# A change to a kernel

A Trainium2 kernel in raw Bass. Each change is traced through the code before it is run; then its result is given, and at the end why.

## The inputs

From the reference program:

~~~python
kernel_name = 'mk_gnn_resnorm_d4_gnn_r16_e42ae9'
~~~

The reference program's inputs, by name, type and shape:

~~~text
x: float32 [6250, 128]
src: int32 [100000]
dst: int32 [100000]
edge_attr_4: float32 [100000, 4]
edge_attr_8: float32 [100000, 8]
node_vec1: float32 [6250, 1]
L0_gnn_w_lin1_s: float32 [32, 32]
L0_gnn_w_lin1_v: float32 [32, 32]
L0_gnn_fc_w1: float32 [8, 64]
L0_gnn_fc_w2: float32 [64, 128]
L0_gnn_w_lin2_s: float32 [64, 32]
L0_gnn_w_lin2_v: float32 [64, 32]
L1_gnn_W0: float32 [128, 256]
L1_gnn_b0: float32 [256]
L1_gnn_W1: float32 [256, 256]
L1_gnn_b1: float32 [256]
L1_gnn_W2: float32 [256, 256]
L1_gnn_b2: float32 [256]
L1_gnn_W3: float32 [256, 128]
L1_gnn_b3: float32 [128]
L1_gnn_a0: float32 [1]
L1_gnn_a1: float32 [1]
L1_gnn_a2: float32 [1]
L1_gnn_g0: float32 [256]
L1_gnn_beta0: float32 [256]
L1_gnn_g1: float32 [256]
L1_gnn_beta1: float32 [256]
L1_gnn_g2: float32 [256]
L1_gnn_beta2: float32 [256]
L2_gnn_W_self: float32 [128, 128]
L2_gnn_b_self: float32 [128]
L2_gnn_W_neigh: float32 [128, 128]
L2_gnn_b_neigh: float32 [128]
L3_gnn_W_src: float32 [128, 128]
L3_gnn_W_dst: float32 [128, 128]
L3_gnn_att_src: float32 [2, 64]
L3_gnn_att_dst: float32 [2, 64]
L3_gnn_bias: float32 [128]
L3_gnn_prelu_w: float32 [128]
~~~

## The kernel

This version passes the check below. Parts that the changes do not touch are left out, as marked.

~~~python
import numpy as np
import concourse.bass as bass
from concourse import mybir
from contextlib import ExitStack
F32 = mybir.dt.float32
I32 = mybir.dt.int32
F16 = mybir.dt.float16
U32 = mybir.dt.uint32
ALU = mybir.AluOpType
ACT = mybir.ActivationFunctionType
AX = mybir.AxisListType
P = 128
N = 6250
E = 100000
D = 128
HID = 256
MUL = 32
# ... lines 18 to 23 left out
G8 = 8
NG = -(-TC // G8)
RING = 4
NCH = NG * G8
AG = 104
ACH = AG * G8
FILLED = {NCH: TC, ACH: E // P + NT}
assert ACH >= TC + NT
# ... lines 32 to 34 left out
assert NT * P >= LEFT * P
# ... lines 36 to 55 left out
VALUE, HOT = 112, 6
NODES = 7
RANKED_AT, SRC_AT, NODES_FROM = 12, 64, 52
RANKED_BEHIND = 6
SHELF = 4
WEIGHTS_BEHIND = 4
# ... lines 62 to 67 stand in the diff
SLOPE = 0.2
class Count:
    def __init__(self, sem):
        self.sem, self.n = sem, 0
class Steps:
    def __init__(self, eng, count):
        self.eng, self.c, self.turn, self.per, self.k = eng, count, None, 0, 0
    def loop(self, turn, per):
        self.turn, self.per, self.k = turn, per, 0
    def end(self, turns):
        assert self.k == self.per, (self.k, self.per)
# ... lines 79 to 89 left out
    def wait(self, but=0):
        self.eng.wait_ge(self.c.sem, self.reached() - but)
class Chip:
    def __init__(self, nc, ctx):
        self.nc, self.ctx = nc, ctx
        sb = self.sb
        self.ps = ctx.enter_context(nc.psum_tensor("ps", [P, 8, 512], F32))
# ... lines 97 to 108 left out
        wide = {"dst": ACH, "src": NCH}
# ... lines 110 to 119 left out
        self.hot = sb("hot", [P, 2, G8, P])
        self.pay = sb("pay", [P, 2, G8, PW])
        self.iota_c = self.hot[0:64, 0, :, :].rearrange("p j n -> p (j n)")[:, 0:NCH]
        sem = self.sem
        self.ready = sem("constants_ready")
        self.held = sem("held")
# ... lines 126 to 140 left out
    def sb(self, name, shape, dt=F32):
        return self.ctx.enter_context(self.nc.sbuf_tensor(name, shape, dt))
    def sem(self, name):
        return Count(self.ctx.enter_context(self.nc.semaphore(name)))
    def hold(self, eng, count, value):
        eng.wait_ge(count.sem, value)
        eng.sem_inc(self.held.sem, 1)
# ... lines 148 to 150 left out
    st = Steps(pool, c.pool)
# ... lines 152 to 167 left out
    st = Steps(dve, c.dve)
# ... lines 169 to 175 left out
    for of in s.reset.values():
# ... lines 177 to 179 left out
    for n, of in s.reset.items():
# ... lines 181 to 183 left out
    st = Steps(dve, c.dve)
# ... lines 185 to 194 left out
    st = Steps(dve, c.dve)
# ... lines 196 to 200 left out
    st = Steps(dve, c.dve)
# ... lines 202 to 207 left out
    st = Steps(dve, c.dve)
# ... lines 209 to 225 left out
    st = Steps(dve, c.dve)
# ... lines 227 to 230 left out
def scan_src(c, s, dve):
# ... lines 232 to 234 left out
    st = Steps(dve, c.dve)
# ... lines 236 to 239 left out
    def masked(b):
        st(dve.scalar_tensor_tensor(in_halves(masks[b % 3]), in_halves(s.pair), float(b), s.value, ALU.is_equal, ALU.mult))
# ... lines 242 to 261 left out
    st(dve.tensor_tensor(s.mask, s.mask, s.run, ALU.subtract)).wait()
# ... lines 263 to 265 left out
    st = Steps(dve, c.dve)
    sums = c.ps[:, banks[0], :]
    cols, full, ones_ = s.cols[k], s.nch, c.ones[0:NB, :]
    count, exc_f, exc_r, rank, f, r, start, end = s.col_i, *(cols[0:NB, i:i + 1] for i in range(7))
# ... lines 270 to 294 left out
def locate(c, s, dve, cut):
    t, n = DCUTS[cut], DCUTS[cut + 1] - DCUTS[cut]
    st = Steps(dve, c.dve)
    bins, base, wide = sort_rows(c, SORT)
    halves = lambda ap: ap.rearrange("p (a e) -> p a e", a=2)
    hot = c.ps[:, HOT:HOT + 2, 0:NB // 2 * n]
# ... lines 301 to 311 left out
    past, step, place = small(8)[:, 0:n], small(9)[:, 0:n], small(10)[:, 0:n]
# ... lines 313 to 316 left out
    st(dve.tensor_tensor(as_bins(halves(two_)), as_bins(hot), in_banks(columns(s.dst_both)), ALU.mult)).wait(but=1)
    st(dve.tensor_tensor(run, run, columns(base), ALU.add)).wait(but=1)
    st(dve.tensor_reduce(both, by_column(two_), AX.X, ALU.add)).wait(but=1)
    st(dve.tensor_tensor(halves(one_), halves(run_), hot, ALU.mult)).wait(but=1)
    st(dve.tensor_copy(both_i, both)).wait(but=1)
    st(dve.tensor_reduce(low, by_column(one_), AX.X, ALU.add)).wait(but=1)
# ... lines 323 to 328 left out
    st(dve.scalar_tensor_tensor(step, past, 0.0, step, ALU.is_lt, ALU.mult)).wait()
    dve.tensor_tensor(s.pos_i[:, t:t + n], place, step, ALU.add).then_inc(s.located.sem, 1)
# ... lines 331 to 333 left out
def positions(c, s, dve, cut):
    t, n = CUT[cut], CUT[cut + 1] - CUT[cut]
    pos = s.pos["src"]
    st = Steps(dve, c.dve)
    area = lambda i: s.tab[:, i * MAXCUT * NB:i * MAXCUT * NB + n * NB].rearrange("p (t b) -> p t b", b=NB)
    small = lambda i, of=1: s.tab[:, 3 * MAXCUT * NB + i * MAXCUT:3 * MAXCUT * NB + (i + of) * MAXCUT]
    hot, one_, two_ = area(0), area(1), area(2)
# ... lines 341 to 346 left out
    step, place = small(8)[:, 0:n], small(9)[:, 0:n]
# ... lines 348 to 350 left out
    st(dve.tensor_tensor(one_, hot, each(base), ALU.mult)).wait(but=1)
    st(dve.tensor_reduce(both, two_, AX.X, ALU.add)).wait(but=1)
    st(dve.tensor_reduce(low, one_, AX.X, ALU.add)).wait(but=1)
# ... lines 354 to 360 left out
    st(dve.scalar_tensor_tensor(step, past, 0.0, step, ALU.is_lt, ALU.mult)).wait()
# ... lines 362 to 364 left out
    exc_f, exc_r, rank, f, r, start, end = (cols[0:NB, i:i + 1] for i in range(7))
    st = Steps(dve, c.dve)
# ... lines 367 to 397 left out
def ranked_pe(c, s, pe, k, turn, banks):
# ... lines 399 to 403 left out
    half = NCH // 2
    for i, bank in enumerate((banks[3], banks[0])):
        last = pe.matmul(c.ps[0:1, bank, 0:half], c.own[0:NB, 0:1], s.past[0:NB, i * half:(i + 1) * half],
                         start=True, stop=True)
# ... lines 408 to 412 left out
    st = Steps(dve, c.dve)
# ... lines 414 to 419 left out
def in_slot(r, per, total=NG):
    return len(range(r, total, per))
def after(i, h, by=1, per=2, total=NG):
# ... lines 423 to 426 left out
def at(q, per, start, n):
    if isinstance(q, int):
        return slice(q * per + start, q * per + start + n)
    return bass.ds(q * per + start, n)
def scale_fc(c, s, dve):
    st = Steps(dve, c.dve)
# ... lines 433 to 436 left out
def ready_weights(c, s, dve):
    v, st = c.nc.vector, Steps(dve, c.dve)
# ... lines 439 to 443 left out
    of = heads(s.wg[:, 0:D + HEADS])
# ... lines 445 to 451 left out
    for i, a in enumerate((0, 1, 1)):
        to = s.attw[:, a, MUL:D].rearrange("p (u i) -> p i u", i=3)[:, i, :]
# ... lines 454 to 462 left out
def place_edges(c, A, s, table):
# ... lines 464 to 471 left out
    width = lambda q, b: min(512, size(q) * P - 512 * b)
# ... lines 473 to 478 left out
    with nc.Block() as block:
        @block.sync
        def _(sp):
# ... lines 482 to 520 left out
        def _(pe):
# ... lines 522 to 566 left out
        def _(dve):
# ... lines 568 to 592 left out
        def _(act):
# ... lines 594 to 600 left out
            def payload(q):
# ... lines 602 to 606 left out
                for b in range(2):
# ... lines 608 to 610 left out
                    to = pay[:, 4 * b:4 * b + k, 0:P].rearrange("p j (a t u) -> p j a t u", a=2, t=2)
# ... lines 612 to 616 left out
            def node(k):
                if k < NB:
                    act.wait_ge(m.turned.sem, m.turned.n + k + 1)
                    nc.scalar.activation(s.ut4[:, k % 4, 0:P], node_turned, ACT.Copy).then_inc(m.back.sem, 1)
# ... lines 621 to 644 left out
        def _(pool):
# ... lines 646 to 676 left out
def keep_src(c, s):
    nc = c.nc
    with nc.Block() as block:
        @block.vector
        def _(dve):
# ... lines 682 to 686 left out
        def _(pool):
# ... lines 688 to 690 left out
    st = Steps(dve, c.dve)
# ... lines 692 to 704 left out
    st = Steps(dve, c.dve)
# ... lines 706 to 709 left out
    v, st = c.nc.vector, Steps(dve, c.dve)
# ... lines 711 to 728 left out
def load_bins(c, eng, k, q):
    _, vals = c.nc.values_load_multi_w_load_instructions(
# ... lines 731 to 734 left out
def lay_places(c, act, bank=PLACES):
    act.activation(c.ps[:, bank, 0:P], c.iota[:, :], ACT.Copy).then_inc(c.places_laid.sem, 1)
def wait_places(c, dve):
    dve.wait_ge(c.places_laid.sem, c.places_laid.n + 1)
def one_hot(c, h, places):
    c.nc.vector.tensor_tensor(c.hot[:, h, :, :], c.ps[:, PLACES, 0:P].unsqueeze(1).broadcast_to([P, G8, P]),
                              places.broadcast_to([P, G8, P]), ALU.is_equal).then_inc(c.hot_ready.sem, 1)
def add_item(c, dve, i, bin_, width, product):
# ... lines 743 to 745 left out
    to = c.acc[:, bass.ds(bin_, 1), 0:width]
    c.nc.vector.tensor_tensor(to, to, product, ALU.add).then_inc(c.added.sem, 1)
def left_hot(c, s, dve, k, of, loaded=0):
# ... lines 749 to 762 left out
def left_add(c, dve, order, k, width, ahead):
# ... lines 764 to 767 left out
    to = c.acc[:, order(k), 0:width]
    c.nc.vector.tensor_tensor(to, to, c.ps[:, i % ahead:i % ahead + 1, 0:width], ALU.add).then_inc(c.added.sem, 1)
# ... lines 770 to 785 left out
def stash(c, s, sp, h, rows):
    half_group = G8 // 2
    to = tiles(s.stash[h * half_group * P:(h + 1) * half_group * P, 0:rows.shape[2]], half_group, 0)
    sp.dma_start(to, rows).then_inc(c.stashed[h % (2 * RING)].sem, 16)
# ... lines 790 to 795 left out
def end_pass(c, per, size, chunks=NCH, items=NCH + NT):
# ... lines 797 to 802 left out
def messages(c, s, table, layer):
# ... lines 804 to 815 left out
    with nc.Block() as block:
        @block.sync
        def _(sp):
            def load(i, r):
# ... lines 820 to 824 left out
                sp.dma_start(s.pay4[:, r, :, :], rows3[:, at(q, G8, 0, G8), :]).then_inc(m.pay[r].sem, 16)
# ... lines 826 to 849 left out
        def _(act):
            def indices(i, r):
                q = RING * i + r
                act.wait_ge(m.pay[r].sem, i * 16 + (m.pay[r].n + 16))
                nc.scalar.activation(c.idx["dst"][:, at(q, G8, 0, G8)], s.pay4[:, r, :, SRC],
                                     ACT.Copy).then_inc(c.idx_ready.sem, 1)
                nc.scalar.activation(c.lo["dst"][:, at(q, G8, 0, G8)], s.pay4[:, r, :, LO],
                                     ACT.Copy).then_inc(m.kept.sem, 1)
            def scaled(i, r):
                q = RING * i + r
                act.wait_ge(m.pay[r].sem, i * 16 + (m.pay[r].n + 16))
                for j in range(G8):
# ... lines 862 to 871 left out
                    if j % 4 == 3:
                        last.then_inc(m.scaled.sem, 1)
# ... lines 874 to 884 left out
        def _(pool):
# ... lines 886 to 890 left out
            pool.wait_ge(m.scaled.sem, m.scaled.n + 2 * NG)
# ... lines 892 to 896 left out
        def _(dve):
            def hot(i, r):
                q = RING * i + r
                dve.wait_ge(m.pay[r].sem, i * 16 + (m.pay[r].n + 16))
                if q >= 2:
                    dve.wait_ge(c.mm.sem, c.mm.n + done((q - 1) * G8))
                places = s.pay4[:, r, :, LO:LO + 1]
                if q < LEFT_GROUPS:
                    places = s.hidden[:, q % 2, :].unsqueeze(2)
                    nc.vector.tensor_tensor(places, s.pay4[:, r, :, LO:LO + 1],
                                            c.outside[:, q * G8:(q + 1) * G8].unsqueeze(2), ALU.add).then_inc(m.masked.sem, 1)
                    dve.wait_ge(m.masked.sem, m.masked.n + q + 1)
                one_hot(c, r % 2, places)
            def products(i, r, b, step):
# ... lines 911 to 914 left out
                if step == 0:
# ... lines 916 to 923 left out
                    dve.wait_ge(m.scaled.sem, q * 2 + (m.scaled.n + b + 1))
# ... lines 925 to 969 left out
        def _(pe):
# ... lines 971 to 1000 left out
def gather(c, pool, k, table, to, ready, size=G8, per=RING, chunks=NCH):
# ... lines 1002 to 1010 left out
def row_of(c, s, r, j, used):
# ... lines 1012 to 1015 left out
    more = c.pay[:, :, :, :].rearrange("p h j w -> p (h j w)") if r == 2 else \
# ... lines 1017 to 1019 left out
def rows_of_half(c, s, h, used):
# ... lines 1021 to 1026 left out
    more = c.pay[:, :, :, :].rearrange("p h j w -> p (h j w)") if r == 2 else \
# ... lines 1028 to 1031 left out
    return ENDS.index(e) if e in ENDS else None
# ... lines 1033 to 1044 left out
class ConvLayer:
# ... lines 1046 to 1072 left out
    def act(self, act, t):
        c, s, m, width = self.c, self.s, self.s.m, self.parts * P
# ... lines 1075 to 1082 left out
        if k is not None:
# ... lines 1084 to 1086 left out
            act.activation(s.layer_t[:, k % 2, 0:width], c.ps[:, 6, 0:width], ACT.Copy).then_inc(m.back.sem, 1)
# ... lines 1088 to 1092 left out
        if k is not None:
# ... lines 1094 to 1096 left out
            to = s.layer_power[k % 2]
            act.activation(to, s.layer_u[:, k % 4, :], ACT.Relu, scale=-1.0).then_inc(m.cut.sem, 1)
            act.wait_ge(m.cut.sem, m.cut.n + k + 1)
            act.activation(to, to, ACT.Exp, scale=-1.0).then_inc(m.powered.sem, 1)
        k = self.due(t, "scale")
        if k is not None:
            b = self.act_order(k)
            act.wait_ge(m.joined.sem, m.joined.n + k + 1)
            act.activation(flat2(c.acc[:, b, 0:HID]), s.layer_u[:, k % 4, :], ACT.Identity,
                           scale=c.dinv[:, b], bias=s.ndinv[:, b]).then_inc(m.part.sem, 1)
    def dve(self, dve, t):
# ... lines 1108 to 1110 left out
        if k is not None:
            dve.wait_ge(m.multiplied.sem, m.multiplied.n + k + 1)
            dve.tensor_tensor(u(k), c.ps[:, 7, 0:HID], s.b[l][:, :], ALU.add).then_inc(m.taken.sem, 1)
# ... lines 1114 to 1140 left out
    def sp(self, sp):
        c, m = self.c, self.s.m
        for a in range(2):
            sp.dma_start(tiles(self.table, NB, HID)[:, NT:NB, a * D:(a + 1) * D], c.x[:, NT:NB, :]).then_inc(c.store.sem, 16)
    def store(self, sp, k):
# ... lines 1146 to 1148 left out
        sp.wait_ge(m.part.sem, m.part.n + k + 1)
        sp.dma_start(tiles(self.table, NB, HID)[:, b, :], c.acc[:, b, 0:HID]).then_inc(c.store.sem, 16)
# ... lines 1151 to 1158 left out
class MessageLayer:
    behind = dict(stage=10, turn=12, back=20, multiply=22, measure=24, gather=25, root=35, invert=37, shift=38, normal=50,
                  store=52)
    after = 60
# ... lines 1163 to 1191 left out
    def act(self, act, t):
        c, s, m = self.c, self.s, self.s.m
        k = self.due(t, "stage")
        if k is not None:
# ... lines 1196 to 1199 left out
            act.activation(self.sums[:, k % 2, 0:AU], flat2(c.acc[:, self.act_order(k), 0:AU]),
                           ACT.Copy).then_inc(m.staged.sem, 1)
        k = self.due(t, "back")
        if k is not None:
            act.wait_ge(m.turned.sem, m.turned.n + k + 1)
            act.activation(s.layer_t[:, k % 2, :], c.ps[:, 2, 0:HID], ACT.Copy).then_inc(m.back.sem, 1)
# ... lines 1206 to 1211 left out
        if k is not None:
# ... lines 1213 to 1219 left out
            act.activation(flat2(c.acc[:, b, 0:D]), flat2(c.x[:, b, :]), ACT.Copy,
                           scale=s.nt[:, k, 1:2]).then_inc(m.part.sem, 1)
# ... lines 1222 to 1247 left out
    def store(self, sp, t):
        c, m = self.c, self.s.m
        k = self.due(t, "store")
        if k is not None:
            self.sp_order.load(k)
            b = self.sp_order(k)
            sp.wait_ge(m.part.sem, m.part.n + k + 1)
# ... lines 1255 to 1261 left out
class ResidualLayer:
# ... lines 1263 to 1290 left out
    def act(self, act, t):
        c, s, m = self.c, self.s, self.s.m
        k = self.due(t, "stage")
        if k is not None:
# ... lines 1295 to 1297 left out
            if k >= 4:
                act.wait_ge(m.part.sem, m.part.n + k - 3)
# ... lines 1300 to 1305 left out
        if k is not None:
# ... lines 1307 to 1309 left out
            act.activation(s.layer_t[:, k % 2, :], c.ps[:, 6, 0:HID], ACT.Copy).then_inc(m.back.sem, 1)
# ... lines 1311 to 1314 left out
    def dve(self, dve, t):
# ... lines 1316 to 1336 left out
        if k is not None:
            dve.wait_ge(m.inverted.sem, m.inverted.n + k + 1)
            dve.tensor_scalar(c.x[:, self.dve_order(k), :], w(k).unsqueeze(1), c.mv[:, k, 0:1], c.rstd[:, k:k + 1],
                              ALU.subtract, ALU.mult).then_inc(m.part.sem, 1)
# ... lines 1341 to 1343 left out
    def store(self, sp, k):
# ... lines 1345 to 1347 left out
        sp.wait_ge(m.part.sem, m.part.n + k + 1)
# ... lines 1349 to 1356 left out
class MeanLayer:
# ... lines 1358 to 1364 left out
        free = s.ex2[0]
# ... lines 1366 to 1371 left out
    def pe(self, pe, t):
# ... lines 1373 to 1397 left out
        if k is not None:
            pe.wait_ge(m.part.sem, m.part.n + k + 1)
# ... lines 1400 to 1402 left out
    def act(self, act, t):
# ... lines 1404 to 1418 left out
        if k is not None:
# ... lines 1420 to 1425 left out
            act.activation(self.rows[:, k % 2, 0:D + HEADS], c.ps[:, 5, 0:D + HEADS], ACT.Copy).then_inc(m.node_taken.sem, 1)
        k = self.due(t, "multiply")
        if k is not None:
# ... lines 1429 to 1431 left out
            act.activation(s.layer_t[:, k % 2, :], c.ps[:, 6, 0:2 * P], ACT.Copy).then_inc(m.back.sem, 1)
# ... lines 1433 to 1437 left out
        if k is not None:
# ... lines 1439 to 1441 left out
            act.activation(self.node_t[:, k % 2, :], c.ps[:, 4, 0:P], ACT.Copy).then_inc(m.node_back.sem, 1)
    def dve(self, dve, t):
# ... lines 1444 to 1478 left out
        if k is not None:
# ... lines 1480 to 1482 left out
            dve.tensor_scalar(self.new[:, k % 2, :], self.w[:, k % 2, :], c.mv[:, k, 0:1], c.rstd[:, k:k + 1],
                              ALU.subtract, ALU.mult).then_inc(m.part.sem, 1)
    def sp(self, sp):
        c, s, m = self.c, self.s, self.s.m
        width = D + HEADS
        sp.dma_start(tiles(self.table, NB, width)[:, NT:NB, 0:D], c.x[:, NT:NB, :]).then_inc(c.store.sem, 16)
        sp.dma_start(tiles(self.table, NB, width)[:, NT:NB, D:width], c.x[:, NT:NB, 0:HEADS]).then_inc(c.store.sem, 16)
    def store(self, sp, k):
        c, m = self.c, self.s.m
        width = D + HEADS
# ... lines 1493 to 1510 left out
def aggregate(c, s, k, table, width, used, columns=(0, 0), before=None, slots=False, layer=None):
    nc = c.nc
    n0, per = columns
    half, half_group = NCH // 2, G8 // 2
    m = s.m
    step = G8 // per if per else 0
# ... lines 1517 to 1522 left out
    last_ = n0 + per * NG == NCH
    joins = before is join_src
    with nc.Block() as block:
        @block.scalar
        def _(act):
# ... lines 1528 to 1555 left out
        def _(pool):
# ... lines 1557 to 1562 left out
            to = lambda q, j: row_of(c, s, q // 2 % RING, (q % 2) * half_group + j, used)[:, 0:width]
# ... lines 1564 to 1567 left out
        def _(dve):
# ... lines 1569 to 1578 left out
            def hot(i, r):
                q = RING * i + r
                if q >= 2:
                    dve.wait_ge(c.mm.sem, c.mm.n + done((q - 1) * G8))
                one_hot(c, r % 2, c.lo[k][:, at(q, G8, 0, G8)].unsqueeze(2))
# ... lines 1584 to 1610 left out
        def _(pe):
# ... lines 1612 to 1648 left out
        def _(sp):
# ... lines 1650 to 1654 left out
            if joins:
                sp.wait_ge(s.joined.sem, s.joined.n + 1)
                sp.dma_start(tiles(s.left_places, STASH * half_group, 1),
                             c.lo["src"][:, 0:STASH * half_group].unsqueeze(2), allow_slow_non_contiguous=True).then_inc(m.sent.sem, 16)
# ... lines 1659 to 1686 left out
    if per:
        for x in (m.column, m.valued, m.placed):
            x.n += NG * per
        m.evicted.n += last_
SLOTS_EACH = 3
def load_slots(c, s, sp, g):
    _, vals = c.nc.values_load_multi_w_load_instructions(
        s.slot_row[0:1, g * G8:(g + 1) * G8], engines=[mybir.EngineType.SP], min_val=0, max_val=(NCH - 1) * P,
        skip_runtime_bounds_check_because="rows of whole columns or of what is left of a bin")
    for j in range(G8):
        sp.dma_start(s.slot_of[:, g * G8 + j, :], s.dst_rows[bass.ds(vals[j], P), SRC:LO + 1]).then_inc(s.m.slots.sem, 16)
def slots_dve(c, s, dve):
    v, m, st = c.nc.vector, s.m, Steps(dve, c.dve)
    cols, left, own = s.cols["dst"], c.left["dst"], c.own
    exc_f, exc_r, rank, f, r, start, end = (cols[0:NT, i:i + 1] for i in range(7))
    whole_row, left_row = cols[0:NT, 7:8], s.size_key[0:NT, 0:1]
    past, rest = s.bin_hot, s.slot_rest
    half = ACH // 2
# ... lines 1705 to 1715 left out
    v.tensor_tensor(left_row, left_row, whole_row, ALU.subtract).then_inc(m.listed.sem, 1)
    dve.wait_ge(m.listed.sem, m.listed.n + 2)
    rows, row = c.ps[0:1, 4:6, 0:half], s.slot_f
# ... lines 1719 to 1721 left out
    st(v.tensor_scalar(c.lo["dst"][:, :].rearrange("p (a t) -> p a t", a=2), c.ps[:, 6:8, 0:half], own[:, 0:1], OUTSIDE,
# ... lines 1723 to 1725 left out
    bins = s.bin_all[:, :].rearrange("p (a t) -> p a t", a=2)
    st(v.tensor_copy(bins, c.ps[:, 4:6, 0:half]))
    st(v.memset(s.new_bin[:, :], 1.0)).wait()
    st(v.tensor_copy(c.bin_of["dst"][0:1, :], s.bin_all[0:1, :]))
# ... lines 1730 to 1736 stand in the diff
    past, rest = s.bin_hot, s.slot_rest
    pe.wait_ge(m.listed.sem, m.listed.n + 1)
    for a in range(2):
        of = slice(a * half, (a + 1) * half)
        pe.matmul(c.ps[0:1, 4 + a, 0:half], whole_row, past[0:NT, of], start=True, stop=False)
        pe.matmul(c.ps[0:1, 4 + a, 0:half], left_row, rest[:, of], start=False, stop=True)
        pe.matmul(c.ps[:, 6 + a, 0:half], s.slot_full, past[0:NT, of], start=True, stop=False)
        last = pe.matmul(c.ps[:, 6 + a, 0:half], s.slot_cut, rest[:, of], start=False, stop=True)
    last.then_inc(m.listed.sem, 1)
    pe.wait_ge(m.listed.sem, m.listed.n + 3)
    for a in range(2):
        last = pe.matmul(c.ps[:, 4 + a, 0:half], s.slot_own, past[0:NT, a * half:(a + 1) * half], start=True, stop=True)
    last.then_inc(m.listed.sem, 1)
def slots_taken(c, s, dve):
    v, m = c.nc.vector, s.m
    dve.wait_ge(m.slots.sem, m.slots.n + 16 * ACH)
    v.tensor_copy(c.idx["dst"][:, :], s.slot_of[:, :, 0])
    v.tensor_tensor(c.lo["dst"][:, :], c.lo["dst"][:, :], s.slot_of[:, :, 1], ALU.add)
def over(row, n):
    return row.unsqueeze(1).broadcast_to([P, n, row.shape[1]])
CUTS = (0, 8, 16, 24, 32, 40, 45, NT)
# ... lines 1758 to 1762 left out
def turn_tiles(c, s, pe, of, parts, weights, width, slots, apart=False):
    m = s.m
    def turn(k):
        if k >= 2:
            pe.wait_ge(m.back.sem, m.back.n + k - 1)
        for a in range(parts):
            last = pe.transpose(c.ps[:, k % 2, a * P:(a + 1) * P], of(k)[:, a * P:(a + 1) * P], c.ident[:, :])
# ... lines 1770 to 1772 left out
    for k in range(NT):
# ... lines 1774 to 1776 left out
        for a in range(parts):
            lo = a * width if apart else 0
            last = pe.matmul(c.ps[:, 2 + k % slots, lo:lo + width], s.ut4[:, k % 4, a * P:(a + 1) * P],
# ... lines 1780 to 1783 left out
def bring_back(c, s, act, k, width):
# ... lines 1785 to 1788 left out
    c.nc.scalar.activation(s.ut4[:, k % 4, 0:width], c.ps[:, k % 2, 0:width], ACT.Copy).then_inc(m.back.sem, 1)
def cut_moments(c, s, st, g, width, sign=1.0):
# ... lines 1791 to 1798 left out
    st.wait(but=1)
    st(v.tensor_tensor(mo, mo, mo, ALU.mult))
    st(v.tensor_scalar(mean, mean, 0.5 * sign, None, ALU.mult)).wait(but=1)
    st(v.scalar_tensor_tensor(var, mo, 0.25 * width, var, ALU.mult, ALU.add)).wait()
    st(v.tensor_scalar(var, var, 1.0 / width, EPS, ALU.mult, ALU.add)).wait()
# ... lines 1804 to 1810 left out
def newton(st, y, of, e):
    eng = st.eng
    for i in range(3):
        st(eng.tensor_tensor(e, of, y, ALU.mult)).wait()
        st(eng.tensor_tensor(e, e, y, ALU.mult)).wait()
        st(eng.tensor_scalar(e, e, -0.5, 1.5, ALU.mult, ALU.add)).wait()
        last = eng.tensor_tensor(y, y, e, ALU.mult)
# ... lines 1818 to 1820 left out
def final_glue(c, s, out):
# ... lines 1822 to 1832 left out
    with nc.Block() as block:
        @block.scalar
        def _(act):
            def divided(g):
                if g >= 3:
                    act.wait_ge(m.joined.sem, m.joined.n + g - 2)
                for k in range(CUTS[g], CUTS[g + 1]):
                    to = ratio(g)[:, k - CUTS[g], :].rearrange("p (h u) -> p h u", h=HEADS)
# ... lines 1841 to 1843 left out
                last.then_inc(m.scaled.sem, 1)
            def normal(g):
# ... lines 1846 to 1849 left out
                last.then_inc(m.part.sem, 1)
# ... lines 1851 to 1858 left out
        def _(dve):
# ... lines 1860 to 1865 left out
            for g in range(NCUT + 1):
# ... lines 1867 to 1869 left out
                if t:
                    dve.wait_ge(m.scaled.sem, m.scaled.n + g + 1)
# ... lines 1872 to 1888 left out
        def _(pool):
# ... lines 1890 to 1896 left out
        def _(sp):
            for g in range(NCUT):
                to = min(CUTS[g + 1], NT - 1)
                sp.wait_ge(m.part.sem, m.part.n + g + 1)
                sp.dma_start(full[:, CUTS[g]:to, :], c.x[:, CUTS[g]:to, :]).then_inc(c.store.sem, 16)
# ... lines 1902 to 1905 left out
    for x in (m.scaled, m.part, m.joined, m.centred, m.moments, m.rooted):
        x.n += NCUT
def attend(c, s, table):
    nc = c.nc
    m = s.m
    HW = CH + 1
    width = HEADS * HW
    half = ACH // 2
    places = 7
    bank = lambda j: (5, 6, 4)[j % 3]
    listed_in = lambda a, b: (6, 4, 0, 1)[2 * a + b]
    weight8 = c.ps[:, 4, 64:64 + HEADS * G8].rearrange("p (j a) -> p j a", j=G8)
# ... lines 1918 to 1923 stand in the diff
            def masked(i, r, b):
                q = RING * i + r
                if b == 0:
                    act.wait_ge(c.hot_ready.sem, q + (c.hot_ready.n + 1))
                    nc.scalar.activation(s.mask8[:, :, :], hot_of(r), ACT.Copy, scale=-1.0,
                                         bias=1.0).then_inc(m.masked.sem, 1)
                    act.wait_ge(m.masked.sem, q + (m.masked.n + 1))
                    act.wait_ge(c.gathered[r].sem, i * (16 * G8) + (c.gathered[r].n + 16 * (G8 - spared(q, G8, ACH))))
                if not first(q):
                    act.wait_ge(m.flipped.sem, q * 4 + (m.flipped.n + b - 3))
                rows = heads(ring_rows(c, r, width))
                for j in (2 * b, 2 * b + 1):
                    for a in range(HEADS):
                        last = nc.scalar.activation(s.hot_v[:, j, a, :], s.mask8[:, j, :], ACT.Identity,
                                                    bias=rows[:, j, a, CH:HW], scale=NEG)
                last.then_inc(m.scaled.sem, 1)
            def turned(i, r):
                q = RING * i + r
                for b in range(2):
                    act.wait_ge(m.turned.sem, q * 2 + (m.turned.n + b + 1))
                    nc.scalar.activation(s.hot_t[:, 4 * b:4 * b + 4, :].rearrange("p j n -> p (j n)"),
                                         c.ps[:, 2 + b, :], ACT.Copy).then_inc(m.back.sem, 1)
            def factor(i, r):
                q = RING * i + r
                act.wait_ge(m.maxed.sem, q + (m.maxed.n + 1))
# ... lines 1949 to 1975 stand in the diff
            def ready(q):
                if q >= RING:
                    c.hold(pool, m.weighted, m.weighted.n + q - RING + 1)
            gather(c, pool, "dst", table, lambda q, j: ring_rows(c, q % RING, width)[:, j, :], ready, chunks=ACH)
        @block.vector
        def _(dve):
            st = Steps(dve, c.dve)
            def hot(i, r):
                q = RING * i + r
                if not first(i):
                    dve.wait_ge(c.mm.sem, q * G8 + (c.mm.n - (RING - 1) * G8))
                nc.vector.tensor_tensor(hot_of(r), c.ps[:, places, 0:P].unsqueeze(1).broadcast_to([P, G8, P]),
                                        c.lo["dst"][:, at(q, G8, 0, G8)].unsqueeze(2).broadcast_to([P, G8, P]),
                                        ALU.is_equal).then_inc(c.hot_ready.sem, 1)
            def chunk_max(i, r, b):
                q = RING * i + r
                dve.wait_ge(m.flipped.sem, q * 4 + (m.flipped.n + b + 1))
# ... lines 1993 to 2025 stand in the diff
                dve.wait_ge(m.looked.sem, q + (m.looked.n + 1))
                e8 = c.ps[:, 4, 0:4 * G8].rearrange("p (j k) -> p j k", j=G8)
# ... lines 2028 to 2035 stand in the diff
                wt = heads(s.wt)
                nc.vector.tensor_tensor(wt[:, :, :, 0:CH], rows[:, :, :, 0:CH],
                                        weight8.unsqueeze(3).broadcast_to([P, G8, HEADS, CH]),
                                        ALU.mult).then_inc(m.weighted.sem, 1)
            def add(q, r, j, bin_):
# ... lines 2041 to 2043 left out
                for a in range(HEADS):
                    if not (first(q) and j == 0):
                        dve.wait_ge(c.added.sem, q * 2 * G8 + (c.added.n + 2 * j + a - 1))
                    to = c.acc[:, bass.ds(bin_, 1), a * HW:(a + 1) * HW].rearrange("p n u -> p (n u)")
                    nc.vector.scalar_tensor_tensor(to, to, s.factor[:, r % 2, j, a:a + 1],
                                                   c.ps[:, bank(j), a * HW:(a + 1) * HW],
# ... lines 2050 to 2068 stand in the diff
            hot(0, 0)
# ... lines 2070 to 2084 stand in the diff
                q = RING * i + r
                if j == 0:
                    pe.wait_ge(c.hot_ready.sem, q + (c.hot_ready.n + 1))
                    if not first(q):
# ... lines 2089 to 2093 left out
            def flip(i, r):
                q = RING * i + r
                for b in range(4):
                    pe.wait_ge(m.scaled.sem, q * 4 + (m.scaled.n + b + 1))
# ... lines 2098 to 2102 left out
                    last.then_inc(m.flipped.sem, 1)
            def look_up(i, r):
                q = RING * i + r
                pe.wait_ge(m.maxed.sem, q + (m.maxed.n + 1))
# ... lines 2107 to 2114 stand in the diff
                if nxt(i, r):
                    flip(*nxt(i, r))
                pe.wait_ge(m.weighted.sem, q + (m.weighted.n + 1))
                pe.wait_ge(m.kept.sem, q + (m.kept.n + 1))
                for j in range(G8):
# ... lines 2120 to 2122 left out
                    pe.matmul(c.ps[:, bank(j), 0:width], hot_of(r)[:, j, :], s.wt[:, j, :],
                              start=True, stop=True).then_inc(c.mm.sem, 1)
                    if nxt(i, r, 2):
                        turn(*nxt(i, r, 2), j)
                if nxt(i, r):
                    pe.wait_ge(c.added.sem, q * 2 * G8 + (c.added.n + 2 * 5 + 2))
                    look_up(*nxt(i, r))
# ... lines 2130 to 2133 left out
            for a in range(HEADS):
                for b in range(2):
                    last = pe.matmul(c.ps[:, listed_in(a, b), 0:half], s.scores_t[0:NT, a * P:(a + 1) * P],
                                     s.bin_hot[0:NT, b * half:(b + 1) * half], start=True, stop=True)
# ... lines 2138 to 2144 left out
            written_out(AG, product, RING)
    end_pass(c, RING, G8, ACH, ACH)
    m.node_turned.n += 1
    m.listed.n += 3
    c.added.n += ACH
    for x in (m.turned, m.back):
        x.n += 2 * AG
    for x in (m.scaled, m.flipped, m.reduced):
        x.n += 4 * AG
    for x in (m.looked, m.scored, m.powered, m.kept, m.weighted, m.masked, m.maxed, m.factored):
        x.n += AG
class Scratch:
    pass
def gnn(nc, A, out, upto=None):
    with ExitStack() as ctx:
        c = Chip(nc, ctx)
        s = Scratch()
        sb = c.sb
        flat = c.acc[:, :, :].rearrange("p n w -> p (n w)")
        at_ = [0]
        def lay(width, dt=F32):
# ... lines 2166 to 2185 left out
        for n in sorted({b - a for a, b in zip(DCUTS, DCUTS[1:])}):
            s.reset[n] = resets[:, start:start + NB * n]
            start += NB * n
        assert start <= 2 * TC
# ... lines 2190 to 2192 left out
        assert at_[0] <= NB * AW
        s.fld = sb("fld", [P, TC, 6])
        s.attr = s.fld[:, :, :].rearrange("p t w -> p (t w)")[:, 0:4 * TC].rearrange("p (t w) -> p t w", w=4)
        s.ends = s.fld[:, :, :].rearrange("p t w -> p (t w)")[:, 4 * TC:6 * TC].rearrange("p (t w) -> p t w", w=2)
        s.pay4 = s.fld[:, :, :].rearrange("p t w -> p (t w)")[:, 0:4 * G8 * PW].rearrange(
# ... lines 2198 to 2204 left out
        hot0, hot1 = (c.hot[0:64, h, :, :].rearrange("p j n -> p (j n)") for h in range(2))
# ... lines 2206 to 2212 left out
        s.ex = s.hot_v[:, :, :, :].rearrange("p j a n -> p (j a n)")[:, 0:2 * SEGT * HID].rearrange(
            "p (g n w) -> p g n w", g=2, n=SEGT)
        s.hot_t = s.prod[:, :, :].rearrange("p j a -> p (j a)")[:, 0:G8 * P].rearrange("p (j n) -> p j n", j=G8)
# ... lines 2216 to 2220 left out
        s.u = sb("u", [P, 2, HID])
        s.unused = s.u[:, :, 0:PW]
        s.dot = s.u[:, :, :].rearrange("p a n -> p (a n)")[:, 0:4 * 3 * MUL].rearrange(
            "p (j a u) -> p j a u", j=4, a=3)
        s.ut = sb("ut", [P, 2, 4 * P])
        s.ut4 = s.ut[:, :, :].rearrange("p a n -> p (a n)").rearrange("p (r n) -> p r n", r=4)
# ... lines 2227 to 2232 stand in the diff
        s.iota_a = fld[0:64, 3 * ACH:4 * ACH]
        left = 4 * NCH + NCH // 2 + P // 2
        assert left <= 4 * ACH + 2 * HID and left + 2 * HID + 2 * P <= 6 * TC
        left = 6 * TC - 2 * HID - 2 * P
        assert left >= 4 * ACH
        s.left_rows = fld[:, left:left + 2 * HID].rearrange("p (r w) -> p r w", r=2)
        s.left_hot = fld[:, left + 2 * HID:left + 2 * HID + 2 * P].rearrange("p (r n) -> p r n", r=2)
# ... lines 2240 to 2244 left out
        s.slot_of = kept[:, 0:2 * ACH].rearrange("p (t w) -> p t w", w=2)
        s.columns = fld[:, 0:4 * NCH].rearrange("p (k t) -> p k t", k=4)
        s.sums = fld[:, 0:NCH]
        s.sum_i = fld[:, 2 * NCH:3 * NCH].bitcast(I32)
        s.wide = fld[:, 4 * NCH:4 * NCH + NCH // 2].bitcast(F16)
        s.narrow = fld[:, 4 * NCH + NCH // 2:4 * NCH + NCH // 2 + P // 2].bitcast(F16)
        free = s.prod[:, :, :].rearrange("p j a -> p (j a)")
        s.kept_i, s.col_h = (free[:, i * TC:(i + 1) * TC].bitcast(I32) for i in range(2))
        s.slot_rest = free[0:NT, 0:ACH]
        s.slot_full, s.slot_own, s.slot_cut = (free[0:NT, ACH + i * P:ACH + (i + 1) * P] for i in range(3))
        s.col_hot = free[:, 0:4 * NCH // 2].bitcast(F16).rearrange("p (r t) -> p r t", r=4)
        s.row_hot = s.u[:, :, :].rearrange("p a n -> p (a n)")[:, 0:4 * P // 2].bitcast(F16).rearrange(
            "p (r n) -> p r n", r=4)
        s.row_val = s.ut[:, :, :].rearrange("p a n -> p (a n)")[:, 0:4 * P].bitcast(F16).rearrange(
            "p (r k n) -> p r k n", r=4, k=2)
# ... lines 2260 to 2274 stand in the diff
        s.nt = sb("nt", [P, NB, HEADS])
        s.rcnt = sb("rcnt", [P, NB])
        s.ndinv = sb("ndinv", [P, NB])
        s.newton = sb("newton", [P, NB])
        s.degree = sb("degree", [P, NB])
        s.guess = sb("guess", [P, NB], I32)
        s.has = sb("has", [P, NB])
        s.lin1 = sb("lin1", [P, P])
# ... lines 2283 to 2293 stand in the diff
        s.bself, s.bneigh = sb("bself", [P, D]), sb("bneigh", [P, D])
        s.wg, s.wdst = sb("wg", [P, D + 4]), sb("wdst", [P, D])
        s.att, s.attw = sb("att", [P, 2, D]), sb("attw", [P, 2, D])
        s.bias, s.prelu = sb("bias", [P, D]), sb("prelu", [P, D])
        two = lambda ap: ap.rearrange("(a p) n -> p a n", p=P)
# ... lines 2299 to 2301 left out
        s.weights = [(s.lin2[0:2 * MUL, 0:MUL], A["L0_gnn_w_lin2_s"]),
# ... lines 2303 to 2306 left out
                     (halves(s.w[2]), two(A["L1_gnn_W2"])), (halves(s.w3), two(A["L1_gnn_W3"])),
# ... lines 2308 to 2315 left out
        for i in range(3):
            s.first_weights += [(s.lin1[MUL + i:P:3, MUL * (i + 1):MUL * (i + 2)], A["L0_gnn_w_lin1_v"])]
            s.weights += [(s.b[i][:, :], each(A[f"L1_gnn_b{i}"])), (s.gain[i][:, :], each(A[f"L1_gnn_g{i}"])),
                          (s.shift[i][:, :], each(A[f"L1_gnn_beta{i}"])), (s.sig[:, i:i + 1], each(A[f"L1_gnn_a{i}"]))]
# ... lines 2320 to 2324 left out
        t2, t3 = dram("table_gcn1", (NB * P, HID)), dram("table_gcn2", (NB * P, HID))
        t4, t5 = dram("table_gcn3", (NB * P, HID)), dram("table_mean", (NB * P, D))
# ... lines 2327 to 2342 left out
        m.masked = c.sem("masks_ready")
        m.flipped = c.sem("masked_scores_turned")
        m.maxed = c.sem("running_maxima_ready")
# ... lines 2346 to 2353 left out
        m.scaled = c.sem("scaled_ready")
# ... lines 2355 to 2358 left out
        m.back = c.sem("turned_tile_back")
# ... lines 2360 to 2363 left out
        m.part = c.sem("segment_ready")
# ... lines 2365 to 2378 left out
        m.scored = c.sem("edge_scores_ready")
# ... lines 2380 to 2386 left out
def run(c, A, s, out, tables, upto):
    nc = c.nc
    t0, t1, t2, t3, t4, t5, t6 = tables
    ps, acc, x = c.ps, c.acc, c.x
# ... lines 2391 to 2393 left out
    def dump():
        with nc.Block() as block:
            @block.sync
            def _(sp):
# ... lines 2398 to 2411 left out
    with nc.Block() as block:
        @block.vector
        def _(dve):
# ... lines 2415 to 2450 left out
~~~

## The check

Each version is built for the chip and then run in the instruction-level simulator with its race detector on. The run must end, and the outputs must be finite and agree with the reference within bounds. A version can fail by a data race, a semaphore race, a deadlock, NaN or inf, wrong values, a read of memory that it has not written, or a refusal by the build. The simulator fills memory that was never written with NaN and refuses most reads of bytes that still belong to an earlier tile.

## Change 1, to the kernel above

~~~diff
--- before.py
+++ after.py
@@ -62,6 +62,8 @@
 SILU_NORM = 1.6791767923989418
 NEG = -1.0e38
 SEGT = 5
+TOPS = 13
+NODES_APART = 80
 assert LEFT * P + P <= SPLIT
 NSEG = NB // SEGT
 HEADS, CH = 2, 64
@@ -1730,7 +1732,7 @@
     st(v.tensor_tensor(s.new_bin[:, 1:ACH], s.bin_all[:, 1:ACH], s.bin_all[:, 0:ACH - 1], ALU.not_equal)).wait()
     st(v.tensor_scalar(s.new_bin[:, :], s.new_bin[:, :], NEG, None, ALU.mult))
     st(v.memset(s.nt[:, NT:NB, :], 0.0))
-    st(v.memset(s.top[:, :, :, :], NEG)).wait()
+    st(v.memset(s.top[:, :, :], NEG)).wait()
 def slots_pe(c, s, pe):
     m, half = s.m, ACH // 2
     whole_row, left_row = s.cols["dst"][0:NT, 7:8], s.size_key[0:NT, 0:1]
@@ -1918,6 +1920,15 @@
     nxt = lambda i, r, by=1: after(i, r, by, RING, AG)
     hot_of = lambda r: c.hot[:, r, :, :] if r < 2 else s.hot_more[:, r - 2, :, :]
     heads = lambda ap: ap.rearrange("p j (h u) -> p j h u", h=HEADS)
+    def node_fields(first_, last_):
+        part = int(first_ >= NODES_APART * G8)
+        of = s.node_fields[part][:, first_ - part * NODES_APART * G8:last_ - part * NODES_APART * G8, :, :]
+        return of
+    fields_of = lambda q: node_fields(q * G8, (q + 1) * G8)
+    def old_and_new(q):
+        t = q % TOPS * G8
+        of = s.top[:, t:t + G8, :]
+        return bass.AP(of.tensor, of.offset, [list(of.ap[0]), [HEADS, G8], [HEADS, 2], [1, HEADS]])
     with nc.Block() as block:
         @block.scalar
         def _(act):
@@ -1949,27 +1960,35 @@
                 nc.scalar.activation(s.factor[:, r % 2, :, :], s.drop[:, :, :], ACT.Exp).then_inc(m.factored.sem, 1)
             def body(i, r):
                 q = RING * i + r
-                if nxt(i, r):
-                    for b in range(3):
-                        masked(*nxt(i, r), b)
+                early = 2 if q + 2 < AG - 1 else 0
+                if nxt(i, r, 2):
+                    for b in range(early):
+                        masked(*nxt(i, r, 2), b)
                 act.wait_ge(m.scored.sem, q + (m.scored.n + 1))
                 nc.scalar.activation(weight8, s.z[:, :, :], ACT.Exp).then_inc(m.powered.sem, 1)
                 nc.scalar.activation(heads(s.wt)[:, :, :, CH], s.z[:, :, :], ACT.Exp).then_inc(m.kept.sem, 1)
                 if nxt(i, r):
-                    masked(*nxt(i, r), 3)
                     turned(*nxt(i, r))
+                if nxt(i, r, 2):
+                    for b in range(early, 4):
+                        masked(*nxt(i, r, 2), b)
+                if nxt(i, r):
                     factor(*nxt(i, r))
             lay_places(c, nc.scalar, places)
             for a in range(HEADS):
                 for b in range(2):
                     act.wait_ge(m.listed.sem, m.listed.n + 2)
-                    last = nc.scalar.activation(s.nt_of[:, b * half:(b + 1) * half, a], c.ps[:, listed_in(a, b), 0:half],
-                                                ACT.Copy)
+                    cuts = (b * half, (b + 1) * half) if b == 0 else (half, NODES_APART * G8, ACH)
+                    for of, to in zip(cuts, cuts[1:]):
+                        last = nc.scalar.activation(node_fields(of, to)[:, :, 1, a],
+                                                    c.ps[:, listed_in(a, b), of - b * half:to - b * half], ACT.Copy)
             last.then_inc(m.listed.sem, 1)
             for b in range(4):
                 masked(0, 0, b)
             turned(0, 0)
             factor(0, 0)
+            for b in range(4):
+                masked(0, 1, b)
             written_out(AG, body, RING)
         @block.gpsimd
         def _(pool):
@@ -1993,33 +2012,28 @@
                 nc.vector.tensor_reduce(s.mx8[:, 2 * b:2 * b + 2, :].rearrange("p j a -> p (j a)"),
                                         c.ps[:, b % 2, :].rearrange("p (k e) -> p k e", e=P),
                                         AX.X, ALU.max).then_inc(m.reduced.sem, 1)
-            def node_scores(i, r):
-                q = RING * i + r
-                nc.vector.tensor_copy(s.nt8[:, :, 0:2], s.nt_of[:, at(q, G8, 0, G8), :])
-                st(nc.vector.tensor_copy(s.top[:, r % 2, 0, :], s.top[:, 1 - r % 2, G8, :]))
             def running_max(i, r, step):
                 q = RING * i + r
-                top, ou, ad = s.top[:, r % 2, :, :], s.ou[:, :, :, :], s.nt8[:, :, 0:2]
+                t = q % TOPS * G8
                 pen = s.new_bin[:, at(q, G8, 0, G8)]
+                ends = fields_of(q)[:, :, 0:3:2, :]
                 st.wait()
                 if step == 0:
+                    if q and t == 0:
+                        st(nc.vector.tensor_copy(s.top[:, 0, :], s.top[:, TOPS * G8, :])).wait()
                     dve.wait_ge(m.reduced.sem, q * 4 + (m.reduced.n + 4))
                     for a in range(HEADS):
-                        st(nc.vector.tensor_tensor_scan(top[:, 1:G8 + 1, a], pen, s.mx8[:, :, a], top[:, 0, a:a + 1],
-                                                        ALU.add, ALU.max))
+                        st(nc.vector.tensor_tensor_scan(s.top[:, t + 1:t + G8 + 1, a], pen, s.mx8[:, :, a],
+                                                        s.top[:, t, a:a + 1], ALU.add, ALU.max))
                 elif step == 1:
-                    st(nc.vector.tensor_tensor(ou[:, 0], top[:, 0:G8, :], pen.unsqueeze(2).broadcast_to([P, G8, HEADS]),
-                                               ALU.add))
-                    st(nc.vector.tensor_tensor(ou[:, 1], top[:, 1:G8 + 1, :], ad, ALU.add))
+                    st(nc.vector.tensor_tensor(ends, old_and_new(q), fields_of(q)[:, :, 0:2, :], ALU.add))
                 elif step == 2:
-                    st(nc.vector.tensor_tensor(ou[:, 0], ou[:, 0], ad, ALU.add))
+                    st(nc.vector.scalar_tensor_tensor(ends, ends, SLOPE, ends, ALU.mult, ALU.max))
                 elif step == 3:
-                    st(nc.vector.scalar_tensor_tensor(ou, ou, SLOPE, ou, ALU.mult, ALU.max))
-                else:
-                    st(nc.vector.tensor_copy(s.nt8[:, :, 2:4], ou[:, 1]))
                     if not first(q):
                         dve.wait_ge(m.factored.sem, q + m.factored.n)
-                    nc.vector.tensor_tensor(s.drop[:, :, :], ou[:, 0], ou[:, 1], ALU.subtract).then_inc(m.maxed.sem, 1)
+                    nc.vector.tensor_tensor(s.drop[:, :, :], ends[:, :, 0, :], ends[:, :, 1, :],
+                                            ALU.subtract).then_inc(m.maxed.sem, 1)
             def weigh(i, r):
                 q = RING * i + r
                 dve.wait_ge(c.gathered[r].sem, i * (16 * G8) + (c.gathered[r].n + 16 * (G8 - spared(q, G8, ACH))))
@@ -2028,8 +2042,7 @@
                 z, rows = s.z[:, :, :], heads(ring_rows(c, r, width))
                 st(nc.vector.tensor_tensor(z, rows[:, :, :, CH], e8[:, :, 0:2], ALU.add)).wait()
                 st(nc.vector.scalar_tensor_tensor(z, z, SLOPE, z, ALU.mult, ALU.max)).wait()
-                st(nc.vector.tensor_tensor(z, z, e8[:, :, 2:4], ALU.subtract)).wait()
-                nc.vector.tensor_scalar(z, z, 0.0, None, ALU.min).then_inc(m.scored.sem, 1)
+                nc.vector.tensor_tensor(z, z, e8[:, :, 2:4], ALU.subtract).then_inc(m.scored.sem, 1)
                 if nxt(i, r):
                     chunk_max(*nxt(i, r), 0)
                 dve.wait_ge(m.powered.sem, q + (m.powered.n + 1))
@@ -2050,19 +2063,16 @@
                                                    ALU.mult, ALU.add).then_inc(c.added.sem, 1)
             def body(i, r):
                 q = RING * i + r
-                if r == 0:
-                    st.loop(i, 11 * RING)
-                if nxt(i, r, 2):
-                    hot(*nxt(i, r, 2))
+                if nxt(i, r, 3):
+                    hot(*nxt(i, r, 3))
                 weigh(i, r)
                 if nxt(i, r):
                     chunk_max(*nxt(i, r), 1)
-                    node_scores(*nxt(i, r))
                     chunk_max(*nxt(i, r), 2)
                     chunk_max(*nxt(i, r), 3)
                 bins = load_bins(c, mybir.EngineType.DVE, "dst", q)
                 for j in range(G8):
-                    if nxt(i, r) and j < 5:
+                    if nxt(i, r) and j < 4:
                         running_max(*nxt(i, r), j)
                     add(q, r, j, bins[j])
             wait_places(c, dve)
@@ -2070,15 +2080,17 @@
             dve.wait_ge(m.node_turned.sem, m.node_turned.n + 1)
             nc.vector.tensor_copy(s.scores_t[:, :], c.ps[0:NB, 5, 0:HEADS * P]).then_inc(m.listed.sem, 1)
             dve.wait_ge(m.listed.sem, m.listed.n + 3)
-            node_scores(0, 0)
+            for of, to in ((0, NODES_APART * G8), (NODES_APART * G8, ACH)):
+                held = node_fields(of, to)
+                st(nc.vector.tensor_tensor(held[:, :, 0, :], held[:, :, 1, :],
+                                           s.new_bin[:, of:to].unsqueeze(2).broadcast_to([P, to - of, HEADS]), ALU.add))
             for b in range(4):
                 chunk_max(0, 0, b)
-            for step in range(5):
+            for step in range(4):
                 running_max(0, 0, step)
             hot(0, 1)
+            hot(0, 2)
             written_out(AG, body, RING)
-            assert st.k == 11 * RING - 8
-            st.c.n += (AG // RING) * 11 * RING - 8
         @block.tensor
         def _(pe):
             def turn(i, r, j):
@@ -2107,8 +2119,8 @@
                 for b in range(2):
                     pe.wait_ge(m.back.sem, q * 2 + (m.back.n + b + 1))
                     for j in range(4 * b, 4 * b + 4):
-                        last = pe.matmul(c.ps[:, 4, 4 * j:4 * j + 4], s.hot_t[:, j, :], s.nt8[:, j, :],
-                                         start=True, stop=True)
+                        last = pe.matmul(c.ps[:, 4, 4 * j:4 * j + 4], s.hot_t[:, j, :],
+                                         fields_of(q)[:, j, 1:3, :].rearrange("p k a -> p (k a)"), start=True, stop=True)
                 last.then_inc(m.looked.sem, 1)
             def product(i, r):
                 q = RING * i + r
@@ -2227,6 +2239,11 @@
         s.ex2 = (s.hot_v[:, :, :, :].rearrange("p j a n -> p (j a n)"),
                  c.pay[:, :, :, :].rearrange("p h j w -> p (h j w)"))
         s.st6 = sb("st6", [P, NB, 6])
+        s.all_weights = sb("all_weights", [P, NODES_APART * G8 * 3 * HEADS])
+        lain = [0]
+        def weight(width):
+            lain[0] += width
+            return s.all_weights[:, lain[0] - width:lain[0]]
         fld = s.fld[:, :, :].rearrange("p t w -> p (t w)")
         s.new_bin, s.bin_all = fld[:, 0:ACH], fld[:, 2 * ACH:3 * ACH]
         s.slot_row, s.slot_f = fld[0:1, ACH:2 * ACH].bitcast(I32), fld[0:1, 0:ACH]
@@ -2260,15 +2277,16 @@
         s.layer_t = s.ut[:, :, :].rearrange("p a n -> p (a n)")[:, 4 * P:8 * P].rearrange("p (r n) -> p r n", r=2)
         s.layer_u = s.ex2[0][:, G8 * HID:G8 * HID + 4 * HID].rearrange("p (r n) -> p r n", r=4)
         s.layer_power = (s.u[:, 1, :], free[:, 4 * NCH // 2:4 * NCH // 2 + HID])
-        s.nt_of = fld[:, ACH + 2 * G8 * P:3 * ACH + 2 * G8 * P].rearrange("p (t a) -> p t a", a=HEADS)
+        node_fields = lambda ap: ap.rearrange("p (t k a) -> p t k a", k=3, a=HEADS)
+        more = ACH + 2 * G8 * P
+        s.node_fields = (node_fields(s.all_weights[:, :]),
+                         node_fields(fld[:, more:more + (AG - NODES_APART) * G8 * 3 * HEADS]))
         s.scores_t = s.ut[0:NB, :, :].rearrange("p a n -> p (a n)")[:, 0:HEADS * P]
         s.bin_hot = s.ex2[0][0:NB, 2 * G8 * P:2 * G8 * P + ACH]
         s.hot_more = fld[:, ACH:ACH + 2 * G8 * P].rearrange("p (h j n) -> p h j n", h=2, j=G8)
-        s.top = sb("top", [P, 2, G8 + 1, HEADS])
-        s.ou = sb("ou", [P, 2, G8, HEADS])
+        s.top = sb("top", [P, TOPS * G8 + 1, HEADS])
         s.drop = sb("drop", [P, G8, HEADS])
         s.factor = sb("factor", [P, 2, G8, HEADS])
-        s.nt8 = sb("nt8", [P, G8, 2 * HEADS])
         s.mask8 = s.prod[:, :, :].rearrange("p j a -> p (j a)")[:, G8 * P:2 * G8 * P].rearrange(
             "p (j n) -> p j n", j=G8)
         s.mx8 = sb("mx8", [P, G8, HEADS])
@@ -2283,11 +2301,9 @@
         s.fc1 = sb("fc1", [8, 64])
         s.fc2 = sb("fc2", [64, P])
         s.lin2 = sb("lin2", [P, 4 * MUL])
-        s.w = [sb("w0", [P, HID]), sb("w1", [P, 2 * HID]), sb("w2", [P, 2 * HID])]
-        s.w3 = sb("w3", [P, 2 * D])
-        s.b = [sb(f"b{l}", [P, HID]) for l in range(3)]
-        s.gain = [sb(f"gain{l}", [P, HID]) for l in range(3)]
-        s.shift = [sb(f"shift{l}", [P, HID]) for l in range(3)]
+        s.w = [weight(HID), weight(2 * HID), weight(2 * HID)]
+        s.w3 = weight(2 * D)
+        s.b, s.gain, s.shift = ([weight(HID) for l in range(3)] for _ in range(3))
         s.b3 = sb("b3", [P, D])
         s.sig = sb("sig", [P, 3])
         s.wself, s.wneigh = sb("wself", [P, D]), sb("wneigh", [P, D])
~~~

### Trace

1. Hunks in order.
 - Constants `TOPS = 13`, `NODES_APART = 80`.
 - `slots_dve`: the memset of `s.top` becomes 3-D.
 - `attend` head: `node_fields`, `fields_of`, `old_and_new`.
 - Act: `masked` runs two groups ahead instead of one; node scores go to field 1 of `s.node_fields`; `masked(0, 1, b)` joins the prologue.
 - DVE: `node_scores` goes; `running_max` has 4 steps on `s.top` and the fields; the `ALU.min` on `z` goes; `hot` runs three ahead; the `st.loop` accounting goes.
 - PE: `look_up` reads fields 1:3 instead of `s.nt8`.
 - Memory: `all_weights` replaces 13 weight tensors; node fields alias it and `fld`; `top` grows, `ou` and `nt8` go.

2. Sizes. P=128, TC=782, NCH=784, ACH=832, AG=104, G8=8, HEADS=2. `all_weights` has 80*8*3*2 = 3840 columns. The carved weights are 256+512+512 = 1280, plus `w3` 256, plus nine of 256 = 2304, total 3840: an exact fit. `top` goes from 36 to 210 words, `ou` and `nt8` give back 64: net +440 bytes per partition. No total can be formed; the growth is small.

3. Does the second part of the fields fit in `fld`? `more` = 832+2048 = 2880, width 24*48 = 1152, end 4032. `fld` has 4692 columns, and the old `nt_of` covered 2880 to 4544, so this is a subset. `hot_more` is 832..2880 and `new_bin` 0..832: disjoint from it.

4. Are the aliased weights dead? `s.w`, `s.w3`, `s.b`, `s.gain`, `s.shift` load the `L1_gnn` tensors for the GCN tables; `attend` reads the table written by `MeanLayer`, in a later block. The visible `final_glue` names none of them. Uses such as `s.b[l][:, :]` slice an AP as well as a handle. The body of `halves` is left out.

5. Field indices. Act with b=0 writes 0..416; b=1 has cuts (416, 640, 832). `node_fields(640, 832)` gives part 1, columns 0..192 = 24*8. The PSUM slices are 0..224 and 224..416. `fields_of(79)` is 632..640 in part 0; `fields_of(80)` starts part 1 at 0. The integer comparison needs an integer q; the removed assertion `st.k == 11 * RING - 8` shows only that the last turn is traced with i and r as integers; the other turns likely are too. Likely closed.

6. Written before read? Field 1 comes from Act; its last copy increments `listed`, and DVE waits for n+3 before `held[:, :, 0, :]` = field 1 + `new_bin`. Field 2 is first written by step 1 as part of `ends` (0:3:2), then read by step 2 and by PE. PE waits `m.maxed`, which step 3 raises after `st.wait()` has covered step 2. Fields are distinct per q, so no later group overwrites what PE reads.

7. Arithmetic of step 1. `old_and_new` reads top[t+j+k]: k=0 is the old maximum, k=1 the new one. The inputs 0:2 are nt+pen and nt. So field 0 = old+pen+nt and field 2 = new+nt, as `ou[:, 0]` and `ou[:, 1]` were. The in-place overlap is element on same element for field 0; field 2 is no input. pen is 0 or -1e38; top stays at or above about -1e38 because `mx8` does, so the sum is about -2e38, finite in fp32. PE takes `(k a)` of fields 1:3, contiguous 4 columns in nt8's old order.

8. Operand legality. The operands have a partition dim and three free dims ([6,8],[4,2],[1,2]); the existing `wt` multiply has three free dims too. The hand-built AP keeps dim 0 from `of.ap[0]` and later steps inside the row, meeting the Trainium skill's SBUF page, by which partitions come from dim 0 alone: the last index read is 96+7+1 = 104 of 105.

9. The `top` window. q=0: t=0, initial top[0]=NEG from the memset. q=1: t=8, initial top[8], the last output of q=0. q=12: t=96, outputs 97..104. q=13: t=0, so top[104] is copied to top[0] with `.wait()`, then scanned. q=103: 103 mod 13 = 12, t=96. Every step begins with `st.wait()`, which orders these on DVE.

10. `Steps` without `loop`: turn stays None, as in the prologue and other straight-line functions. The manual `st.c.n +=` belonged to loop counting and goes with it. The counting body is left out.

11. `hot` three ahead. In body q it writes slot (q+3)%4 = (q-1)%4 after `mm` reaches n+(q+3)*8-24 = n+8q, i.e. every product through q-1. q=1: group 4 waits for 8. The PE turn of q-1 is earlier on PE; Act's mask copy of q-1 precedes `scaled`, the flip and that product. `hot(0, 2)` in the prologue overwrites the start of the `bin_all` area, whose values were copied to `bin_of` and compared to form `new_bin` in `slots_dve`. Total 3+101 = 104 calls.

12. Does `masked` two ahead deadlock? Body q, early parts: `hot_ready` q+3 was issued in DVE body q-1; flips (q+1, 0) and (q+1, 1) need scaled(q+1) from Act body q-1 and banks freed by reductions of q. Neither needs scored(q). Then Act does scored, powered, kept, `turned(q+1)`. Flips (q+1, 2) and (q+1, 3) need reductions 0 and 1 of q+1, which DVE does after scored(q) and powered(q). The gather of q+2 holds only on weighted(q-2). `factor(q+1)` needs maxed(q+1), issued during adds of q, which need kept(q): already done. The exact waits of the flip on `reduced` are left out. q=101: early=0, all four parts of 103 come late; the same chain holds. No cycle.

13. Prologue: Act `factor(0, 0)` needs maxed(0), then `masked(0, 1)` needs hot_ready 2 and flips of 0; DVE issues `hot(0, 1)` after step 3. `scaled` totals 4*104, matching `x.n += 4 * AG`.

14. `mask8` is single. Does masked(q+2, 0) overwrite it while masked(q+1, 3) still reads? Previously the scored wait stood between them; now only `hot_ready` and factor's wait on maxed(q) do, and neither implies scaled(q+1, 3). Both reader and writer are Act. The Trainium skill's TensorE page gives Act a strict FIFO queue, and its ScalarE page has back-to-back activations overlap by about 93 ns. That is not a completion claim, but the hazard is write-after-read, where the write trails its own reads through the same pipeline. The stale case measured on the VectorE page is read-after-write, and here that edge has its own `m.masked` wait. It stays a residual risk if the detector counts such pairs.

15. `hot_v` is rewritten only after flipped reaches 4q+b-3, i.e. flip (q-1, b). `hot_t` by `turned(q+1)` comes after scored(q), which follows looked(q). Closed.

16. Without `min`, is z dangerous? Real edges have z at most rounding above 0. Foreign or spared slots have a zero hot row, so e8=0 and z is a plain leaky score; exp is finite for moderate scores, and the product with the zero hot row is 0. The last z read of bank 4 now carries `scored` itself, and Act waits on it before writing `weight8`: no bank collision. Step 3 keeps the `factored` wait before writing `drop`.

17. Weighing: indices, aliases, counts and cycles close. The riskiest new access is Act's earlier rewrite of `mask8`, an in-order write-after-read on one engine, with `m.masked` ordering the following reads; among cross-engine accesses it is PE's read of the fields, closed by `pe.wait_ge(m.maxed.sem, q + (m.maxed.n + 1))`. A pass is forecast, with a data race as the main alternative.

Verdict before the run: it passes the check (chance of passing: 77 in 100).

### Result

The version was refused by the build.

~~~text
AssertionError: scalar_tensor_tensor: in0 lowers to [[3840, 128], [6, 8], [4, 2], [1, 2]], which has 3 free dimensions of more than one element; the compiler back end takes at most two besides the partition dimension (contiguous dimensions merge: slice or rearrange the operand so that they do, or issue one scalar_tensor_tensor per outer index) (the compiler back end: "ScalarTensorTensor instruction requires 2D or 3D inputs")
  line 2437, in run: attend(c, s, t6)
  line 1999, in attend: @block.vector
  line 2090, in _: running_max(0, 0, step)
  line 2031, in running_max: st(nc.vector.scalar_tensor_tensor(ends, ends, SLOPE, ends, ALU.mult, ALU.max))
~~~

## Trying a fix

The build refuses `scalar_tensor_tensor` because `in0` lowers to `[[3840, 128], [6, 8], [4, 2], [1, 2]]`: 128 partitions at row step 3840, then 8 chunks, 2 fields and 2 heads. `ends` is `fields_of(q)[:, :, 0:3:2, :]`. A chunk has 3*2 = 6 words, and fields 0 and 2 lie 4 words apart, so no two free dimensions merge. The old operand `ou` was a contiguous tensor and merged. The change's step 2 line, first traced by `running_max(0, 0, step)`, sets the fault off. A repair that keeps `scalar_tensor_tensor` has to apply the leaky slope to both fields with at most two free dimensions per operand. Fixing the field index leaves `[6, 8], [1, 2]` and takes two instructions; the layout stays as PE reads it. The `scalar_tensor_tensor` on `z`, which the change leaves as it was, needs no mending: `z` has only chunks and heads.

~~~diff
--- before.py
+++ after.py
@@ -2029,5 +2029,7 @@
                     st(nc.vector.tensor_tensor(ends, old_and_new(q), fields_of(q)[:, :, 0:2, :], ALU.add))
                 elif step == 2:
-                    st(nc.vector.scalar_tensor_tensor(ends, ends, SLOPE, ends, ALU.mult, ALU.max))
+                    for k in range(2):
+                        end = ends[:, :, k, :]
+                        st(nc.vector.scalar_tensor_tensor(end, end, SLOPE, end, ALU.mult, ALU.max))
                 elif step == 3:
                     if not first(q):
~~~

Each operand now has two free dimensions, and the two instructions touch disjoint fields, so neither waits on the other. Step 3 opens with `st.wait()`, which likely covers both increments, since the fixed per-turn count of `11 * RING` is gone. No space is added. Later faults may have been hidden: step 1 adds in place through three free dimensions, and Act rewrites `mask8` with no wait on its own reads. A pass is more likely than not. Chance of passing: 72 in 100.

The patched version failed with a data race.

~~~text
RaceCondition: Single-core race (core 0)
WRITE(prod) without proper synchronization with prior op READ(prod) which is Activation instruction #7929, but this WRITE is only synchronized with Activation instructions through #7927.
Prior Instruction I-142777 : ACT Activation out=[dt.float32@hot_v_set+128:[[3072, 128], [1, 128]]] in=[dt.float32@prod_set+1024:[[2080, 128], [1, 128]], dt.float32@rows_set+2209:[[4160, 128], [1, 1]], -100000000000000000000000000000000000000, 0] func=ActivationFunctionType.Identity 
Current Instruction I-142796 : ACT Activation wait:S[one_hot_ready]>=591 out=[dt.float32@prod_set+1024:[[2080, 128], [1, 1024]]] in=[dt.float32@fld_set+832:[[4692, 128], [1, 1024]], 1, -1, 0] func=ActivationFunctionType.Copy  update:S[masks_ready]++1
~~~

### A second try, on top of the first

The first fault is gone: the build passes, and a data race that the refusal hid shows. It is the risk of step 14. Activation #7929 reads `prod_set+1024`, which is `mask8`, and writes `hot_v_set+128`, chunk 0 of head 1, in `masked`. The later mask copy (`one_hot_ready` >= 591) rewrites all 1024 columns of `mask8`, synchronized with Activation only through #7927, likely the earlier group's own mask copy. Before change 1, `factor` stood between two groups' masks: `maxed` of a group follows its four flips and so its `scaled`. With masks two groups ahead, `factor(*nxt(i, r))` waits for an older group, and nothing covers the reads. The repair has Act wait for the `scaled` counts of all earlier groups, 4q, before the copy; `mask8` and the order stay.

~~~diff
--- before.py
+++ after.py
@@ -1937,4 +1937,6 @@
                 if b == 0:
                     act.wait_ge(c.hot_ready.sem, q + (c.hot_ready.n + 1))
+                    if not first(q):
+                        act.wait_ge(m.scaled.sem, q * 4 + m.scaled.n)
                     nc.scalar.activation(s.mask8[:, :, :], hot_of(r), ACT.Copy, scale=-1.0,
                                          bias=1.0).then_inc(m.masked.sem, 1)
~~~

Each group raises `scaled` four times, the last after its final read of `mask8`, so 4q covers every earlier reader. These increments come from earlier Act instructions, so the wait adds no cycle, and the total stays 4 * AG. Other buffers keep waits: `flipped` for `hot_v`, `mm` for `hot_of`, `scored` for `hot_t`. What remains is a further fault behind this race, such as another pair on one engine or a value difference from the dropped `min`. Chance of passing: 77 in 100.

The patched version passed the check.

The run confirms both repairs together: the operand split passed the build in the first run, and the second passed the check; the patched version was not run on a chip. For the check the patch cures both faults. It keeps the change whole, at the price of one more instruction in step 2 and a wait on Act before the mask copy. The tries left unsaid that the body of `first(q)` is left out.

## Why change 1 failed

The rule comes from the message: a `scalar_tensor_tensor` takes at most two free dimensions besides the partition, after merging. Before the change `s.ou` gave the instruction one contiguous run. Step 1 writes the same `ends` through `tensor_tensor` and was not refused, so the limit met is that of `scalar_tensor_tensor`.

The hidden second fault has its own rule: for the detector, program order on Act does not order a write after an earlier read, so a counted wait or an explicit drain has to cover the reads. The report shows this rule of the check; it does not show a wrong value on a chip.

On a chip. The build refuses this version, so no program exists and nothing reaches a chip.

The trace in hindsight. Step 8 went wrong. It listed exactly the refused pattern and passed it because "the existing `wt` multiply has three free dims too". That multiply is a `tensor_tensor`, while step 2 of `running_max` is a `scalar_tensor_tensor`; one limit was assumed for both. The printed code showed that the change gave the instruction a strided operand in place of a contiguous one. The two-dimension rule itself had to be known of the builder.

Step 14 found the second fault's pair of accesses but left it as a residual risk on in-order grounds; the first run reported it. The step also misnamed the old protection as the `scored` wait. In the starting kernel `masked(*nxt(i, r), 3)` came after that wait, and what stood before the next mask copy was the wait of `factor` on `m.maxed` for the same group. The patched version waits on `m.scaled` instead.

Step 12 also slips, without effect on its conclusion: it puts reduction 0 of q+1 after `powered(q)`, but `weigh` issues `chunk_max(*nxt(i, r), 0)` before its wait on `m.powered`.

To carry over. When a change moves a `scalar_tensor_tensor` operand from a contiguous scratch tensor to a strided view, write out its step and count pairs, merge what merges, and allow at most two free dimensions of more than one element; a `tensor_tensor` with more is no precedent. When a change moves a writer of a single buffer ahead of a wait, find the wait that covered the buffer's last reads, even on one engine.
